# A change to a kernel

A Trainium2 kernel in raw Bass. Each change is traced through the code before it is run; then its result is given, and at the end why.

## The inputs

The reference program's inputs, by name, type and shape:

~~~text
L0_attn_x: float32 [2, 512, 512]
L0_attn_Wq: float32 [512, 512]
L0_attn_Wk: float32 [512, 128]
L0_attn_Wv: float32 [512, 128]
L0_attn_Wo: float32 [512, 512]
L0_ffn_w1q: float32 [1376, 128]
L0_ffn_a1: float32 [2, 512]
L0_ffn_b1: float32 [1376, 2]
L0_ffn_w3q: float32 [1376, 128]
L0_ffn_a3: float32 [2, 512]
L0_ffn_b3: float32 [1376, 2]
L0_ffn_w2q: float32 [512, 344]
L0_ffn_a2: float32 [2, 1376]
L0_ffn_b2: float32 [512, 2]
L1_attn_wq: float32 [512, 4096]
L1_attn_wk: float32 [512, 1024]
L1_attn_wv: float32 [512, 1024]
L1_attn_wo: float32 [4096, 512]
L1_ffn_w_gate_up: float32 [2752, 512]
L1_ffn_w_down: float32 [512, 1376]
~~~

## The kernel

This version passes the check below. Parts that the changes do not touch are left out, as marked.

~~~python
from contextlib import ExitStack
import concourse.bass as bass
from concourse import mybir
F32 = mybir.dt.float32
F32R = mybir.dt.float32r
BF16 = mybir.dt.bfloat16
ALU = mybir.AluOpType
ACT = mybir.ActivationFunctionType
AX_X = mybir.AxisListType.X
P = 128
B, T, D = 2, 512, 512
KT = D // P
NT = B * T // P
QT = T // P
NG, HPG = 8, 4
HD0, HD1 = 16, 128
FF = 1376
FQP = -(-(FF // 4) // P) * P
FH = 4 * FQP
R = 2
# ... lines 21 to 24 left out
J_ALL = 10
class LayerNorm:
    RING = 3
    INVERSES = 5
    def __init__(self, nc, m, ctx, name, banks, folded=False, fresh=False, stats=False, first=0, count=NT, ring=RING,
                 row=None, turns=None, wrap=NT, to=None, parted=None):
        sb = lambda n, shape: ctx.enter_context(nc.sbuf_tensor(f"{name}_{n}", shape, F32))
        sem = lambda n: m.once(nc.alloc_semaphore(f"{name}_{n}"))
        self.nc, self.m, self.folded, self.fresh = nc, m, folded, fresh
        self.first, self.count, self.ring, self.wrap = first, count, ring, wrap
        self.parted = parted or [range(first, first + count)]
# ... lines 36 to 39 left out
        self.row = row or sb("row", [P, ring, D])
        self.bank = turns or banks[0:ring]
# ... lines 42 to 48 left out
        self.turned, self.hi_done, self.lo_done = sem("turned"), sem("hi_done"), sem("lo_done")
# ... lines 50 to 60 left out
    def variances(self, dve, part=0):
        nc, m = self.nc, self.m
        tiles = self.parted[part]
        if self.stats:
            for t in tiles:
                if self.fresh:
                    dve.wait_ge(m.x_loaded[t], 16)
                last = nc.vector.bn_stats(m.stats[:, t, :], m.x[:, t, :])
            self.link(dve, last)
        for t in tiles:
            last = nc.vector.bn_aggr(self.mv[:, t, :], m.stats[:, t, :])
        self.link(dve, last)
        self.link(dve, nc.vector.tensor_scalar(self.mine(self.ve, part), self.mine(self.mv[:, :, 1], part), EPS, None, ALU.add))
        assert self.steps == self.moments + part * (self.moments + self.INVERSES)
    def inverses(self, dve, part=0):
        nc = self.nc
        ve, sd, y0, y1, y2, rstd = (self.mine(x, part) for x in (self.ve, self.sd, self.y0, self.y1, self.y2, self.rstd))
        dve.wait_ge(self.root, part + 1)
        self.link(dve, nc.vector.reciprocal(y0, sd))
        self.link(dve, nc.vector.tensor_tensor(y1, y0, y0, ALU.mult))
        self.link(dve, nc.vector.tensor_tensor(y2, y1, ve, ALU.mult))
        self.link(dve, nc.vector.tensor_scalar(y1, y2, -0.5, 1.5, ALU.mult, ALU.add))
        self.link(dve, nc.vector.tensor_tensor(rstd, y0, y1, ALU.mult))
    def all_tiles(self):
        return range(self.first, self.first + self.count)
    def tokens(self, t):
        at = (self.first + t) % self.wrap
        return slice(at * P, (at + 1) * P)
# ... lines 89 to 96 left out
    def rows(self, dve, t):
        nc, m = self.nc, self.m
        n = self.ring
        if t >= n:
            dve.wait_ge(self.turned, t - n + 1)
        x = self.first + t
        made = nc.vector.tensor_scalar(self.row[:, t % self.ring, :], m.x[:, x, :], self.mv[:, x, 0:1],
                                       self.rstd[:, x:x + 1], ALU.subtract, ALU.mult)
        if self.folded:
            made.then_inc(self.row_made, 1)
            dve.wait_ge(self.row_made, t + 1)
            made = nc.vector.tensor_reduce(self.quarter[:, t % self.ring, :],
                                           self.row[:, t % self.ring, :].rearrange("p (k n) -> p n k", k=KT), AX_X, ALU.add)
        made.then_inc(self.row_ready, 1)
    def low(self, dve, t):
        nc, m = self.nc, self.m
        dve.wait_ge(self.hi_done, t + 1)
        nc.vector.tensor_tensor(self.h_lo[:, :, self.tokens(t)],
                                self.bank[t % len(self.bank)][:, :].rearrange("p (k n) -> p k n", k=KT),
                                self.h_hi[:, :, self.tokens(t)].bitcast(F32), ALU.subtract).then_inc(self.lo_done, 1)
        if self.folded:
            dve.wait_ge(self.f_hi_done, t + 1)
            nc.vector.tensor_tensor(m.f_lo[:, self.tokens(t)], self.fbank[t % self.ring][:, 0:P],
                                    m.f_hi[:, self.tokens(t)].bitcast(F32), ALU.subtract).then_inc(self.lo_done, 1)
# ... lines 121 to 123 left out
    def high(self, act, t):
        nc, m = self.nc, self.m
        act.wait_ge(self.turned, t + 1)
        nc.scalar.activation(self.h_hi[:, :, self.tokens(t)],
                             self.bank[t % len(self.bank)][:, :].rearrange("p (k n) -> p k n", k=KT), ACT.Copy).then_inc(self.hi_done, 1)
        if self.folded:
            nc.scalar.activation(m.f_hi[:, self.tokens(t)], self.fbank[t % self.ring][:, 0:P],
                                 ACT.Copy).then_inc(self.f_hi_done, 1)
# ... lines 132 to 147 left out
NRAW = 6
NRAW_A = 5
def load_attention_piece(sp, m, inp, g, k):
# ... lines 151 to 156 left out
    src = inp[name].rearrange("(k p) n -> p k n", p=P)[:, :, col * P:(col + 1) * P]
# ... lines 158 to 164 left out
def load_feed_forward_piece(sp, m, inp, s, p):
    at, w = FF_TILES[s % len(FF_TILES)]
    if p == 2:
        src = inp["L1_down_t"][at:at + w, :]
    else:
        src = inp["L1_gate_up_t"].rearrange("(k p) n -> p k n", p=P)[:, :, FF * p + at:FF * p + at + w]
# ... lines 171 to 174 left out
def attention1(nc, m, inp, fresh, ahead):
# ... lines 176 to 179 left out
    NC = 6
# ... lines 181 to 185 left out
    LAST = 2 * NG - 1
    with ExitStack() as ctx:
        sb = lambda n, shape, dt=F32: ctx.enter_context(nc.sbuf_tensor(f"a1_{n}", shape, dt))
        ps = lambda n: ctx.enter_context(nc.psum_tensor(f"a1_{n}", [P, 512], F32))
        sem = lambda n: ctx.enter_context(nc.semaphore(f"a1_{n}"))
        w_hi, w_lo = sb("w_hi", [P, NC, KT, P], F32R), sb("w_lo", [P, NC, KT, P], F32R)
# ... lines 192 to 194 left out
        rot_a, rot_b = sb("rot_a", [P, 2, T]), sb("rot_b", [P, 2, T])
# ... lines 196 to 204 left out
        ln = LayerNorm(nc, m, ctx, "n2", score, fresh=fresh, stats=True, first=done, count=NT - done, row=prob[1])
        next_ln = LayerNorm(nc, m, ctx, "n3a", None, count=QT, ring=2, row=rot_a, turns=[xo[(XO_FIRST + XO_ALL * LAST + k) % 2] for k in LN_LAST])
        tables, stats_made = sem("tables"), sem("stats_made")
        scored, turned, pt_used, x_made, v_turned, outed = (sem(n) for n in (
            "scored", "turned", "pt_used", "x_made", "v_turned", "outed"))
        maxed, inverted, normed, ring_read, c_ready, rotated, v_ready, added = (
            sem(n) for n in ("maxed", "inverted", "normed", "ring_read", "c_ready", "rotated", "v_ready", "added"))
        exped, pt_hi_done, c_hi_done, v_read, p_hi_done, v_hi_done, w_hi_done, wo_hi_done = (sem(n) for n in (
            "exped", "pt_hi_done", "c_hi_done", "v_read", "p_hi_done", "v_hi_done", "w_hi_done", "wo_hi_done"))
        summed, p_ready, w_ready, wo_ready = (sem(n) for n in ("summed", "p_ready", "w_ready", "wo_ready"))
# ... lines 215 to 429 left out
        def _(dve):
# ... lines 431 to 439 left out
            def normalise(u, i, pair):
                dve.wait_ge(exped, 16 * u + 4 * i + 2 * (pair + 1))
                heads = slice(2 * pair, 2 * pair + 2)
# ... lines 443 to 448 left out
            def low(u, i, j):
                n = J_ALL * u + J_CUM[i] + j
                dve.wait_ge(pt_hi_done, n + 1)
                nc.vector.tensor_tensor(pt_lo[:, n % NPT, :], ring[n % 2][:, :],
                                        pt_hi[:, n % NPT, :].bitcast(F32), ALU.subtract).then_inc(ring_read, 1)
# ... lines 454 to 560 left out
        def _(act):
# ... lines 562 to 575 left out
            def high(u, i, j):
                n = J_ALL * u + J_CUM[i] + j
                act.wait_ge(turned, n + 1)
                if n >= NPT:
                    act.wait_ge(pt_used, n - NPT + 1)
                nc.scalar.activation(pt_hi[:, n % NPT, :], ring[n % 2][:, :], ACT.Copy).then_inc(pt_hi_done, 1)
# ... lines 582 to 605 left out
            def out_weights_high(g, h):
                slot, landed, count = piece(g, NC + h)
                act.wait_ge(landed, count)
                if g >= 1:
                    act.wait_ge(outed, (QT + HPG - 1) * (2 * g - 1) + QT + h)
                nc.scalar.activation(wo_hi[:, h, :], m.raw[:, slot, :], ACT.Copy).then_inc(wo_hi_done, 1)
# ... lines 612 to 621 left out
            for u in range(-1, 2 * NG):
                now, more = u >= 0, u + 1 < 2 * NG
                g, fresh_out = u // 2, now and u % 2 == 0
                late, early = u % 2 and 1 <= u < LAST, u % 2 == 0 and u + 2 < 2 * NG
# ... lines 626 to 704 left out
        def _(pool):
# ... lines 706 to 723 left out
            for u in range(-1, 2 * NG):
                g, more = u // 2, u + 1 < 2 * NG
                late, early = u % 2 and 1 <= u < LAST, u % 2 == 0 and u + 2 < 2 * NG
# ... lines 727 to 752 left out
                    weights_low(g + 1, 3)
                    weights_low(g + 1, 4)
# ... lines 755 to 772 stand in the diff
                                   m.k2[t][:, :, 0, :].bitcast(F32), ALU.subtract)
def project0(nc, m, inp, fresh):
    NQ, NKV = NG * HPG, NG
    QW, KW = NQ * HD0, NKV * HD0
    W = QW + 2 * KW
    LATE = NT - 1
    PARTS = [range(t, t + 2) for t in range(0, NT, 2)]
    w_v = inp["L0_qkv"].rearrange("(k p) n -> p k n", p=P)
    with ExitStack() as ctx:
        sb = lambda n, shape, dt=F32: ctx.enter_context(nc.sbuf_tensor(f"p0_{n}", shape, dt))
        ps = lambda n: ctx.enter_context(nc.psum_tensor(f"p0_{n}", [P, 512], F32))
# ... lines 784 to 802 stand in the diff
                sp.dma_start(m.x[:, first:first + count, :], m.x_in[:, first:first + count, :]).then_inc(m.x_loaded[first], 16)
            def load_w(k):
# ... lines 805 to 807 left out
            sp.dma_start(m.ident[:, :], inp["c_ident"]).then_inc(m.fetched, 16)
            for k in range(KT - 1):
                load_w(k)
            load_x(2, 2)
# ... lines 812 to 817 stand in the diff
            sp.dma_start(m.mask_t[:, :], inp["c_mask_t"]).then_inc(m.masks, 16)
# ... lines 819 to 829 stand in the diff
            ln.turn(pe, 1)
            for k in range(KT - 1):
                pe.wait_ge(w_hi_done, k + 1)
                for t in range(2):
                    if k == 0:
                        ln.wait(pe, t + 1)
                    for bank, cols in halves:
                        high_passes(t, bank, cols, k)
            for k in range(KT - 1):
                pe.wait_ge(w_ready, k + 1)
# ... lines 840 to 843 left out
            pe.wait_ge(w_hi_done, KT)
            for t in range(2):
                for bank, cols in halves:
                    high_passes(t, bank, cols, KT - 1)
            ln.turn(pe, 3)
            pe.wait_ge(w_ready, KT)
            for t in range(2):
                for bank, cols in halves:
# ... lines 852 to 867 stand in the diff
        @block.scalar
        def _(act):
# ... lines 870 to 876 stand in the diff
                nc.scalar.activation(w_hi[:, k, :], raw_w[:, k, :], ACT.Copy).then_inc(w_hi_done, 1)
            ln.roots(act, 0)
# ... lines 879 to 884 left out
            weights_high(3)
# ... lines 886 to 907 stand in the diff
                dve.wait_ge(hi_done, 2 * t + 2)
                query_low(nc, m, t, rot_a[:, t % 2, :]).then_inc(q_ready, 1)
            def fill(t):
                nc.vector.memset(m.vw[:, t, :, :, 0:3:2, HD0].bitcast(F32), 1.0)
                nc.vector.memset(m.vw[:, t, :, 1, 0:3:2, HD0 + 1:2 * HD0 + 1].bitcast(F32), 0.0)
                nc.vector.memset(m.q2[t][:, :, 3, :].bitcast(F32), 0.0)
            ln.variances(dve, 0)
# ... lines 915 to 920 left out
            fill(2)
            ln.low(dve, 1)
            for t in range(3, NT):
                fill(t)
            ln.variances(dve, 1)
            ln.inverses(dve, 1)
            ln.rows(dve, 2)
# ... lines 928 to 976 stand in the diff
    wo_v = inp["L0_attn_Wo"].rearrange("(k p) n -> p k n", p=P)
    NU = B * NG // 2
    PAIRS = NG // 2
    X2 = 2
    S_BANKS = [1, 2, 4, 4]
    M_ALL = X2 * J_ALL
    NS = 3
    NE, NP, NQ = 3, 4, 2
# ... lines 985 to 992 stand in the diff
    def live(u):
        return 0 <= u < NU
    done = m.hand_over()
    with ExitStack() as ctx:
        sb = lambda n, shape, dt=F32: ctx.enter_context(nc.sbuf_tensor(f"a0_{n}", shape, dt))
        ps = lambda n: ctx.enter_context(nc.psum_tensor(f"a0_{n}", [P, 512], F32))
        sem = lambda n: m.once(nc.alloc_semaphore(f"a0_{n}"))
        wo_hi, wo_lo = sb("wo_hi", [P, KT, D], F32R), sb("wo_lo", [P, KT, D], F32R)
        k_rows = sb("k_rows", [P, 2, X2, T], F32R)
# ... lines 1002 to 1012 left out
        qkbank, hbank, cbank = ps("qkbank"), ps("hbank"), ps("cbank")
        loaded, zeroed = sem("loaded"), sem("zeroed")
        late_rotated, late_summed, late_hi_done, late_ready = (sem(n) for n in (
# ... lines 1016 to 1021 left out
        m.w_hi_done, m.w_ready = nc.alloc_semaphore("f0_w_hi_done"), nc.alloc_semaphore("f0_w_ready")
# ... lines 1023 to 1026 left out
        keys_read, qm_read, score_read, parted, c_read, divided, head_ready, c_ready = (sem(n) for n in (
# ... lines 1028 to 1033 left out
        def _(sp):
            sp.dma_start(m.a_raw[:, :, :], inp["L0_a13"]).then_inc(m.a_loaded, 16)
            sp.dma_start(m.pick[:, :], inp["c_pick"]).then_inc(m.a_loaded, 16)
# ... lines 1037 to 1039 left out
            for g in range(4):
                sp.dma_start(b_raw[32 * g:32 * (g + 1), :], inp["L0_b13e"]).then_inc(m.b_loaded, 16)
# ... lines 1042 to 1045 left out
        def _(pe):
# ... lines 1047 to 1050 left out
            def claim_qkbank(reader, value):
                if emptied:
                    pe.wait_ge(*emptied.pop())
                emptied.append((reader, value))
# ... lines 1055 to 1057 left out
                    pe.wait_ge(score_read, count["score"] - NS)
                return score[(count["score"] - 1) % NS]
# ... lines 1060 to 1072 stand in the diff
                    return
                b, p, n = u // PAIRS, u % PAIRS, QT * u + i
                if again:
                    pe.wait_ge(parted, 2 * (n + 1))
                    claim_qkbank(qm_read, n + 1)
                else:
                    claim_qkbank(q_read, n + 1)
# ... lines 1080 to 1084 left out
            def scores(u, i, x, bank):
# ... lines 1086 to 1088 left out
                if x == 0 and bank == 0:
                    pe.wait_ge(q_read, QT * u + i + 1)
                    if i == 0:
# ... lines 1092 to 1097 stand in the diff
                    nc.tensor.matmul(out[:, 0:n], q_rows[:, bank, :], k_rows[:, u % 2, x, 0:n], start=True,
                                     stop=True).then_inc(scored, 1)
                    return
                for h in range(per):
                    nc.tensor.matmul(out[:, h * n:(h + 1) * n], q_rows[:, bank * per + h, :], k_rows[:, u % 2, x, 0:n],
# ... lines 1103 to 1143 left out
            def turn_tile(t):
                pe.wait_ge(head_ready, QT * (PAIRS * (t // QT + 1) - 1) + t % QT + 1)
                claim_qkbank(c_ready, t + 1)
                for k in range(KT):
                    heads = slice(k * P // HD0, (k + 1) * P // HD0)
# ... lines 1149 to 1162 left out
            def turn_rows(t):
                pe.wait_ge(next_ln.row_ready, t + 1)
                out = claim_score()
                for k in range(KT):
# ... lines 1167 to 1172 stand in the diff
                turn_queries(u - 1, 3, 1)
# ... lines 1174 to 1180 stand in the diff
                weigh(u - 1, 2, 1, 0)
                weigh(u - 1, 2, 0, 1)
# ... lines 1183 to 1274 left out
        def _(dve):
# ... lines 1276 to 1280 left out
            def maxima(u, i, x, bank):
# ... lines 1282 to 1284 left out
                if x == 0 and bank == 0 and QT * u + i >= 2:
                    dve.wait_ge(parted, 2 * (QT * u + i - 1))
                if per == 1:
                    if u == 0 and i == 2:
                        dve.wait_ge(zeroed, 3)
# ... lines 1290 to 1294 left out
            def read_keys(u):
                if not live(u):
                    return
# ... lines 1298 to 1307 stand in the diff
                n = QT * u + i
                dve.wait_ge(qm_turned, n + 1)
# ... lines 1310 to 1312 left out
                nc.vector.tensor_copy(q_max[:, n % NQ, :, :], qkbank[:, :].rearrange("p (h n) -> p h n", h=HPG)).then_inc(qm_read, 1)
# ... lines 1314 to 1321 left out
            def take_heads(u, i):
# ... lines 1323 to 1331 left out
                nc.vector.tensor_tensor(s, view[:, :, :, 0:HD0], s, ALU.add).then_inc(divided, 1)
# ... lines 1333 to 1335 left out
                to = head[:, t, at:at + X2 * HPG, :].rearrange("p (x h) n -> p h x n", x=X2)
                nc.vector.tensor_tensor(to, s, r.unsqueeze(3).to_broadcast([P, HPG, X2, HD0]), ALU.mult).then_inc(head_ready, 1)
            def low(t):
                dve.wait_ge(c_hi_done, t + 1)
                nc.vector.tensor_tensor(c_lo[:, t % 2, :, :], qkbank[:, :].rearrange("p (k n) -> p k n", k=KT),
                                        c_hi[:, t % 2, :, :].bitcast(F32), ALU.subtract).then_inc(c_ready, 1)
# ... lines 1342 to 1345 left out
            def make_row(t):
                if t:
                    dve.wait_ge(scored, turned_at[t - 1][1])
                nc.vector.tensor_scalar(next_ln.row[:, 0, :], m.x[:, t, :], next_ln.mv[:, t, 0:1], next_ln.rstd[:, t:t + 1],
                                        ALU.subtract, ALU.mult).then_inc(next_ln.row_ready, 1)
            def low_row(t):
                dve.wait_ge(next_ln.hi_done, t + 1)
                tok = next_ln.tokens(t)
                nc.vector.tensor_tensor(m.h_lo[:, :, tok], next_score()[:, :].rearrange("p (k n) -> p k n", k=KT),
                                        m.h_hi[:, :, tok].bitcast(F32), ALU.subtract).then_inc(score_read, 1)
            def low_rank_low():
# ... lines 1357 to 1368 stand in the diff
            for u in range(-1, NU + 1):
                first = 2 * (u - PAIRS - 1) if u in (PAIRS + 1, PAIRS + 2) else None
                tail = u == NU
                maxima(u, 1, 0, 1)
                maxima(u, 1, 1, 0)
                maxima(u, 1, 1, 1)
# ... lines 1375 to 1381 stand in the diff
                if first is not None:
                    low(first)
                maxima(u, 2, 0, 2)
                maxima(u, 2, 0, 3)
                if tail:
                    low(QT)
                take_heads(u - 1, 2)
                if tail:
# ... lines 1390 to 1392 left out
                    low(QT + 1)
                    add_tile(QT + 1)
                    low_row(3)
# ... lines 1396 to 1402 stand in the diff
                maxima(u, 2, 1, 3)
                if first is not None:
                    add_tile(first)
                if u == NU - 1:
                    next_ln.inverses(dve)
# ... lines 1408 to 1446 left out
        def _(act):
# ... lines 1448 to 1464 left out
            def high(u, i, x, j):
                if not live(u):
                    return
                mm = weight_at(u, i, x, j)
                act.wait_ge(exped, mm + 1)
                if mm >= NP:
                    act.wait_ge(weighed, mm - NP + 1)
                nc.scalar.activation(p_hi[:, mm % NP, :], prob[:, mm % NE, :], ACT.Copy).then_inc(p_hi_done, 1)
            def high_row(t):
# ... lines 1474 to 1476 left out
                nc.scalar.activation(m.h_hi[:, :, tok], out[:, :].rearrange("p (k n) -> p k n", k=KT),
                                     ACT.Copy).then_inc(next_ln.hi_done, 1)
            def gate_up_high(n):
                act.wait_ge(m.w_loaded[n], 16)
                nc.scalar.activation(gate_up_part(m.w_both[:, 0, :, :], n), gate_up_raw(m, n), ACT.Copy).then_inc(m.w_hi_done, 1)
            def low_rank_high():
                act.wait_ge(m.b_loaded, 16 * 4)
                nc.scalar.activation(m.b_st[:, :], b_raw, ACT.Copy).then_inc(m.b_hi_done, 1)
            def out_weights_high(k):
                act.wait_ge(loaded, 16)
                nc.scalar.activation(wo_hi[:, k, :], raw_wo[:, k, :], ACT.Copy).then_inc(wo_hi_done, 1)
# ... lines 1488 to 1494 stand in the diff
                if t >= 2:
                    act.wait_ge(projected, t - 1)
                nc.scalar.activation(c_hi[:, t % 2, :, :], qkbank[:, :].rearrange("p (k n) -> p k n", k=KT),
                                     ACT.Copy).then_inc(c_hi_done, 1)
            for u in range(-1, NU + 1):
                first = 2 * (u - PAIRS - 1) if u in (PAIRS + 1, PAIRS + 2) else None
                ahead = 2 * (u - PAIRS) if u in (PAIRS, PAIRS + 1) else None
# ... lines 1502 to 1506 left out
                    low_rank_high()
                    tile_high(QT + 3)
# ... lines 1509 to 1518 stand in the diff
                high(u, 0, 1, 0)
                if first is not None:
                    tile_high(first + 1)
                exponentials(u, 1, 0, 0)
                high(u, 1, 0, 0)
                if u == NU - 1:
# ... lines 1525 to 1532 stand in the diff
                high(u, 1, 1, 1)
                exponentials(u, 2, 0, 0)
                read_queries(u + 1, 0)
                high(u, 2, 0, 0)
                if u == NU - 1:
# ... lines 1538 to 1547 stand in the diff
                exponentials(u, 3, 0, 0)
                high(u, 2, 1, 2)
# ... lines 1550 to 1576 left out
        def _(pool):
            def put_maxima(u, i):
                if not live(u):
                    return
                n, t, at = QT * u + i, (u // PAIRS) * QT + i, X2 * HPG * (u % PAIRS)
                heads = m.q2[t][:, at:at + X2 * HPG, 3, :]
                both = nmax[:, i % 2, :, :].rearrange("p h x -> p (h x)")
                pool.wait_ge(score_read, scored_by[n])
# ... lines 1585 to 1592 stand in the diff
                    put_maxima(u, 2)
                if k == 7:
# ... lines 1595 to 1602 left out
                nc.gpsimd.tensor_tensor(p_lo[:, mm % NP, :], prob[:, mm % NE, :], p_hi[:, mm % NP, :].bitcast(F32),
                                        ALU.subtract).then_inc(p_ready, 1)
                if mm == LATE_SUM:
                    pool.wait_ge(late_rotated, 1)
                    nc.gpsimd.tensor_tensor(m.late_a, m.late_a, m.late_b, ALU.add).then_inc(late_summed, 1)
                if mm == LATE_LOW:
                    pool.wait_ge(late_hi_done, 2)
                    key_low(nc, m, NT - 1, m.late_a).then_inc(late_ready, 1)
                if mm in WO_LOW:
                    k = WO_LOW.index(mm)
                    pool.wait_ge(wo_hi_done, k + 1)
                    nc.gpsimd.tensor_tensor(wo_lo[:, k, :], raw_wo[:, k, :], wo_hi[:, k, :].bitcast(F32),
                                            ALU.subtract).then_inc(wo_ready, 1)
            for n in range(2):
                pool.wait_ge(m.w_hi_done, n + 1)
# ... lines 1618 to 1623 left out
def load_gate_up_part(sp, m, inp, n, loaded):
    src = inp["L0_w13_t"].rearrange("p (s n) -> p s n", s=2)
    sp.dma_start(gate_up_raw(m, n), gate_up_part(src, n)).then_inc(loaded, 16)
def feed_forward0(nc, m, inp, ahead):
# ... lines 1628 to 1635 left out
    with ExitStack() as ctx:
        sb = lambda n, shape, dt=F32: ctx.enter_context(nc.sbuf_tensor(f"f0_{n}", shape, dt))
        ps = lambda n: ctx.enter_context(nc.psum_tensor(f"f0_{n}", [P, 512], F32))
        sem = lambda n: m.once(nc.alloc_semaphore(f"f0_{n}"))
        w_hi, w_lo = m.w_both[:, 0, :, :], m.w_both[:, 1, :, :]
# ... lines 1641 to 1651 left out
        ln = LayerNorm(nc, m, ctx, "n1", out, first=QT, count=QT, ring=2)
# ... lines 1653 to 1664 left out
        p_hi_done, p_ready, summed, z_hi_done, z_ready, s_made, s_hi_done, s_read, downed, added, stats_made = (sem(n) for n in (
# ... lines 1666 to 1883 left out
        def _(pe):
# ... lines 1885 to 1904 left out
            def up_base(b, n, second):
                k, at = NM * b + n, tiles[n]
                bank = ubank if second else gate(b, k)
                tok, cols = slice(b * T, (b + 1) * T), slice(at, at + P)
# ... lines 1909 to 2000 left out
def feed_forward1(nc, m, inp, fresh, x_out):
# ... lines 2002 to 2004 left out
    with ExitStack() as ctx:
        sb = lambda n, shape, dt=F32: ctx.enter_context(nc.sbuf_tensor(f"f1_{n}", shape, dt))
        ps = lambda n: ctx.enter_context(nc.psum_tensor(f"f1_{n}", [P, 512], F32))
        sem = lambda n: ctx.enter_context(nc.semaphore(f"f1_{n}"))
        raw = m.raw
        w_hi, w_lo = sb("w_hi", [P, NRAW, 512], F32R), sb("w_lo", [P, NRAW, 512], F32R)
# ... lines 2011 to 2015 left out
        ln = LayerNorm(nc, m, ctx, "n3", out, fresh=fresh, stats=True, first=done, count=NT - done)
        w_hi_done, w_ready, gated, upped, silued, prodded, z_hi_done, z_ready, downed = (sem(n) for n in (
# ... lines 2018 to 2153 left out
def program(nc, inp, out, phases=("attn0", "ffn0", "attn1", "ffn1")):
    with ExitStack() as ctx:
        sb = lambda n, shape, dt=F32: ctx.enter_context(nc.sbuf_tensor(n, shape, dt))
        sem = lambda n: ctx.enter_context(nc.semaphore(n))
        m = Memory()
        m.x = sb("x", [P, NT, D])
        m.ident, m.mask_w = sb("ident", [P, P]), sb("mask_w", [P, T])
# ... lines 2161 to 2179 left out
        def stage(name):
            scope = ExitStack()
            return scope, lambda n, shape, dt=F32: scope.enter_context(nc.sbuf_tensor(n, shape, dt)), name == phases[0]
        def pieces(x, width):
            return [x[:, at:at + width] for at in range(0, x.shape[1], width)]
        QW, KW = NG * HPG * 4 * HD0, NG * 4 * HD0
# ... lines 2186 to 2190 left out
        if "attn0" in phases:
            scope, ssb, fresh = stage("attn0")
            with scope:
                m.q2 = [rows.rearrange("p (h s n) -> p h s n", s=4, n=HD0) for rows in query_rows]
                m.k2 = [rows.rearrange("p (g s n) -> p g s n", s=4, n=HD0) for rows in key_rows]
                m.vw = ssb("vw", [P, NT, NG // 2, 2, 3, 2 * HD0 + 1], F32R)
                m.head = ssb("head", [P, NT, NG * HPG, HD0])
                late = m.head[:, QT:NT, :, :].rearrange("p t h n -> p (t h n)")
                rows = (NG * HPG + NG) * HD0
                m.late_row, m.late_a, m.late_b = (late[:, k * rows:(k + 1) * rows] for k in range(3))
# ... lines 2201 to 2206 stand in the diff
                    project0(nc, m, inp, fresh)
                attend0(nc, m, inp)
        if "ffn0" in phases:
            scope, ssb, fresh = stage("ffn0")
            with scope:
                feed_forward0(nc, m, inp, "attn1" in phases)
# ... lines 2213 to 2241 left out
    same = ["L0_attn_x", "L0_attn_Wo", "L1_attn_wq", "L1_attn_wk", "L1_attn_wv", "L1_attn_wo"]
# ... lines 2243 to 2265 left out
def constants():
    import numpy as np
    ident = np.eye(P, dtype=np.float32)
    key, query = np.arange(P)[None, :], np.arange(P)[:, None]
    mask = np.where(key > query, np.float32(-1e30), np.float32(0))
    row = np.arange(P) % 32 // R
# ... lines 2272 to 2309 left out
~~~

## The check

Each version is built for the chip and then run in the instruction-level simulator with its race detector on. The run must end, and the outputs must be finite and agree with the reference within bounds. A version can fail by a data race, a semaphore race, a deadlock, NaN or inf, wrong values, a read of memory that it has not written, or a refusal by the build. The simulator fills memory that was never written with NaN and refuses most reads of bytes that still belong to an earlier tile.

## Change 1, to the kernel above

~~~diff
--- before.py
+++ after.py
@@ -755,18 +755,19 @@
 def twice(x):
     n = x.shape[1] // HD0
     return x.rearrange("p (h n) -> p h n", n=HD0).unsqueeze(2).to_broadcast([P, n, 2, HD0])
-def rotate_row(nc, m, t, row, rot_a, rot_b):
-    half, heads = HD0 // 2, (NG * HPG + NG)
-    table = lambda x, n: x[:, t % QT, :].unsqueeze(1).to_broadcast([P, n, half])
+def rotate_part(nc, m, t, row, rot_a, rot_b):
+    half, heads = HD0 // 2, row.shape[1] // HD0
+    table = lambda x, n: x[:, t % x.shape[1], :].unsqueeze(1).to_broadcast([P, n, half])
+    cos, sin, nsin = m.late_tables if t == NT - 1 else (m.cos0, m.sin0, m.nsin0)
     nc.vector.tensor_tensor(rot_a.rearrange("p (h n) -> p h n", n=half), row.rearrange("p (h n) -> p h n", n=half),
-                            table(m.cos0, 2 * heads), ALU.mult)
+                            table(cos, 2 * heads), ALU.mult)
     src = row.rearrange("p (h s n) -> p h s n", s=2, n=half)
     dst = rot_b.rearrange("p (h s n) -> p h s n", s=2, n=half)
-    nc.vector.tensor_tensor(dst[:, :, 0, :], src[:, :, 1, :], table(m.nsin0, heads), ALU.mult)
-    return nc.vector.tensor_tensor(dst[:, :, 1, :], src[:, :, 0, :], table(m.sin0, heads), ALU.mult)
+    nc.vector.tensor_tensor(dst[:, :, 0, :], src[:, :, 1, :], table(nsin, heads), ALU.mult)
+    return nc.vector.tensor_tensor(dst[:, :, 1, :], src[:, :, 0, :], table(sin, heads), ALU.mult)
 def query_low(nc, m, t, rotated):
-    return nc.vector.tensor_tensor(m.q2[t][:, :, 1, :], rotated[:, 0:NG * HPG * HD0].rearrange("p (h n) -> p h n", n=HD0),
-                                   m.q2[t][:, :, 0, :].bitcast(F32), ALU.subtract)
+    return nc.vector.scalar_tensor_tensor(m.q2[t][:, :, 1, :], rotated[:, 0:NG * HPG * HD0].rearrange("p (h n) -> p h n", n=HD0),
+                                          float(HD0) ** -0.5, m.q2[t][:, :, 0, :].bitcast(F32), ALU.mult, ALU.subtract)
 def key_low(nc, m, t, rotated):
     at = NG * HPG * HD0
     return nc.gpsimd.tensor_tensor(m.k2[t][:, :, 2, :], rotated[:, at:at + NG * HD0].rearrange("p (g n) -> p g n", n=HD0),
@@ -784,19 +785,17 @@
         sem = lambda n: m.once(nc.alloc_semaphore(f"p0_{n}"))
         raw_w = sb("raw_w", [P, KT, W])
         w_hi, w_lo = sb("w_hi", [P, KT, W], F32R), sb("w_lo", [P, KT, W], F32R)
-        row, rot_a = (sb(n, [P, 2, QW + KW]) for n in ("row", "rot_a"))
+        rot_a = sb("rot_a", [P, 2, QW + KW])
         rot_b = [m.late_a, m.late_b]
         ln_rows = m.head[:, 0:QT, :, :].rearrange("p t h n -> p (t h n)")[:, 0:LayerNorm.RING * D]
-        qbank, kvbank = [ps("qbank0"), ps("qbank1")], [ps("kvbank0"), ps("kvbank1")]
+        qbank, kvbank = [ps(f"qbank{k}") for k in range(3)], [ps(f"kvbank{k}") for k in range(2)]
         ln = LayerNorm(nc, m, ctx, "n0", [ps(f"turned{k}") for k in range(LayerNorm.RING)], fresh=fresh, wrap=QT, to=(m.h0_hi, m.h0_lo),
                        parted=PARTS, row=ln_rows.rearrange("p (r d) -> p r d", d=D))
         loaded, tables = [sem(f"loaded{k}") for k in range(KT)], sem("tables")
-        w_hi_done, w_ready, v_ready, made, read, rotated, summed, hi_done, q_ready, k_ready = (sem(n) for n in (
-            "w_hi_done", "w_ready", "v_ready", "made", "read", "rotated", "summed", "hi_done", "q_ready", "k_ready"))
+        w_hi_done, w_ready, v_read, v_ready, made, q_rotated, rotated, summed, hi_done, q_ready, k_ready = (sem(n) for n in (
+            "w_hi_done", "w_ready", "v_read", "v_ready", "made", "q_rotated", "rotated", "summed", "hi_done", "q_ready", "k_ready"))
         cast = sem("cast")
         block = ctx.enter_context(nc.Block())
-        def row_of(t):
-            return m.late_row if t == LATE else row[:, t % 2, :]
         @block.sync
         def _(sp):
             def load_x(first, count):
@@ -812,6 +811,8 @@
             load_w(KT - 1)
             for to, of in ((m.cos0, "c_cos0"), (m.sin0, "c_sin0"), (m.nsin0, "c_nsin0")):
                 sp.dma_start(to[:, :, :], inp[of]).then_inc(tables, 16)
+            for to, of in zip(m.late_tables, ("c_cos0", "c_sin0", "c_nsin0")):
+                sp.dma_start(to[:, :, :], inp[of][:, QT - 1:QT, :]).then_inc(tables, 16)
             load_x(4, 2)
             load_x(6, 2)
             sp.dma_start(m.mask[:, :], inp["c_mask"]).then_inc(m.masks, 16)
@@ -819,11 +820,11 @@
         @block.tensor
         def _(pe):
             def high_passes(t, bank, cols, k):
-                h, out = ln.tokens(t), bank[t % 2][:, 0:cols.stop - cols.start]
+                h, out = ln.tokens(t), bank[t % len(bank)][:, 0:cols.stop - cols.start]
                 nc.tensor.matmul(out, m.h0_hi[:, k, h], w_hi[:, k, cols], start=(k == 0), stop=False)
                 return nc.tensor.matmul(out, m.h0_lo[:, k, h], w_hi[:, k, cols], start=False, stop=False)
             def low_pass(t, bank, cols, k):
-                out = bank[t % 2][:, 0:cols.stop - cols.start]
+                out = bank[t % len(bank)][:, 0:cols.stop - cols.start]
                 return nc.tensor.matmul(out, m.h0_hi[:, k, ln.tokens(t)], w_lo[:, k, cols], start=False, stop=(k == KT - 1))
             halves = ((qbank, slice(0, QW)), (kvbank, slice(QW, W)))
             ln.turn(pe, 0)
@@ -852,16 +853,14 @@
                     low_pass(t, bank, cols, KT - 1).then_inc(made, 1)
             for t in range(2, NT):
                 ln.wait(pe, t + 1)
-                pe.wait_ge(read, 3 * (t - 1))
-                pe.wait_ge(v_ready, t - 1)
                 for bank, cols in halves:
-                    n = cols.stop - cols.start
+                    if bank is kvbank:
+                        pe.wait_ge(v_ready, t - 1)
+                    elif t >= 3:
+                        pe.wait_ge(q_rotated, t - 2)
                     for k in range(KT):
-                        h = ln.tokens(t)
-                        out = bank[t % 2][:, 0:n]
-                        nc.tensor.matmul(out, m.h0_hi[:, k, h], w_hi[:, k, cols], start=(k == 0), stop=False)
-                        nc.tensor.matmul(out, m.h0_hi[:, k, h], w_lo[:, k, cols], start=False, stop=False)
-                        last = nc.tensor.matmul(out, m.h0_lo[:, k, h], w_hi[:, k, cols], start=False, stop=(k == KT - 1))
+                        high_passes(t, bank, cols, k)
+                        last = low_pass(t, bank, cols, k)
                     last.then_inc(made, 1)
                 if t + 2 < NT:
                     ln.turn(pe, t + 2)
@@ -870,7 +869,8 @@
             def high(t):
                 act.wait_ge(summed, t + 1)
                 r = rot_a[:, t % 2, :]
-                nc.scalar.activation(m.q2[t][:, :, 0:4:2, :], twice(r[:, 0:QW]), ACT.Copy).then_inc(hi_done, 1)
+                nc.scalar.activation(m.q2[t][:, :, 0:4:2, :], twice(r[:, 0:QW]), ACT.Copy,
+                                     scale=float(HD0) ** -0.5).then_inc(hi_done, 1)
                 nc.scalar.activation(m.k2[t][:, :, 0:2, :], twice(r[:, QW:QW + KW]), ACT.Copy).then_inc(hi_done, 1)
             def weights_high(k):
                 act.wait_ge(loaded[k], 16)
@@ -886,22 +886,20 @@
             ln.high(act, 2)
             ln.high(act, 3)
             for t in range(NT):
-                if 4 <= t + 1 < NT:
-                    ln.high(act, t + 1)
-                if t >= 2:
-                    act.wait_ge(rotated, t - 1)
-                act.wait_ge(made, 2 * t + 1)
-                nc.scalar.activation(row_of(t)[:, 0:QW], qbank[t % 2][:, :], ACT.Copy,
-                                     scale=float(HD0) ** -0.5).then_inc(read, 1)
+                if t >= 1:
+                    high(t - 1)
                 act.wait_ge(made, 2 * t + 2)
-                nc.scalar.activation(row_of(t)[:, QW:QW + KW], kvbank[t % 2][:, 0:KW], ACT.Copy).then_inc(read, 1)
-                v = kvbank[t % 2][:, KW:2 * KW].rearrange("p (g x n) -> p g x n", x=2, n=HD0)
-                nc.scalar.activation(m.vw[:, t, :, 1, 0:3:2, 0:HD0], v, ACT.Copy)
-                nc.scalar.activation(m.vw[:, t, :, 0, 0:3:2, 0:HD0], v, ACT.Copy).then_inc(read, 1)
+                kv = kvbank[t % 2]
+                if t == LATE:
+                    nc.scalar.activation(m.late_row[:, 0:QW], qbank[t % 3][:, :], ACT.Copy)
+                    nc.scalar.activation(m.late_row[:, QW:QW + KW], kv[:, 0:KW], ACT.Copy)
+                v = kv[:, KW:2 * KW].rearrange("p (g x n) -> p g x n", x=2, n=HD0)
+                nc.scalar.activation(m.vw[:, t, :, 0, 0:3:2, 0:HD0], v, ACT.Copy)
+                nc.scalar.activation(m.vw[:, t, :, 1, 0:3:2, 0:HD0], v, ACT.Copy).then_inc(v_read, 1)
                 if t < 2:
                     ln.roots(act, t + 2)
-                if t >= 1:
-                    high(t - 1)
+                elif t + 2 < NT:
+                    ln.high(act, t + 2)
         @block.vector
         def _(dve):
             def low(t):
@@ -928,49 +926,55 @@
             ln.rows(dve, 3)
             ln.low(dve, 2)
             ln.low(dve, 3)
-            ln.variances(dve, 2)
-            ln.inverses(dve, 2)
-            dve.wait_ge(tables, 16 * 3)
+            dve.wait_ge(tables, 16 * 6)
             for t in range(NT):
-                if t == 1:
-                    ln.variances(dve, 3)
-                    ln.inverses(dve, 3)
-                if 4 <= t + 3 < NT:
+                if t < LATE:
+                    dve.wait_ge(made, 2 * t + 1)
+                    if t >= 2:
+                        dve.wait_ge(k_ready, t - 1)
+                        dve.wait_ge(q_ready, t - 1)
+                    rotate_part(nc, m, t, qbank[t % 3][:, :], rot_a[:, t % 2, 0:QW], rot_b[t % 2][:, 0:QW]).then_inc(q_rotated, 1)
+                if t >= 2:
+                    low(t - 1)
+                if t >= 2 and t + 3 < NT:
                     ln.rows(dve, t + 3)
-                if 4 <= t + 1 < NT:
-                    ln.low(dve, t + 1)
-                dve.wait_ge(read, 3 * t + 3)
+                dve.wait_ge(v_read, t + 1)
+                if t < LATE:
+                    rotate_part(nc, m, t, kvbank[t % 2][:, 0:KW], rot_a[:, t % 2, QW:QW + KW],
+                                rot_b[t % 2][:, QW:QW + KW]).then_inc(rotated, 1)
                 nc.vector.tensor_tensor(m.vw[:, t, :, 0, 0:3:2, HD0 + 1:2 * HD0 + 1],
                                         kvbank[t % 2][:, KW:2 * KW].rearrange("p (g x n) -> p g x n", x=2, n=HD0),
                                         m.vw[:, t, :, 0, 0:3:2, 0:HD0].bitcast(F32), ALU.subtract).then_inc(v_ready, 1)
-                if t < LATE:
-                    if t >= 2:
-                        dve.wait_ge(k_ready, t - 1)
-                        dve.wait_ge(q_ready, t - 1)
-                    rotate_row(nc, m, t, row_of(t), rot_a[:, t % 2, :], rot_b[t % 2]).then_inc(rotated, 1)
+                if t < 2:
+                    ln.variances(dve, t + 2)
+                    ln.inverses(dve, t + 2)
+                    if t == 0:
+                        ln.rows(dve, 4)
+                if t == 1:
+                    low(0)
+                elif 2 <= t and t + 2 < NT:
+                    ln.low(dve, t + 2)
                 if t == LATE - 1:
                     dve.wait_ge(m.masks, 16 * 2)
                     for to, of in ((m.ident_r, m.ident), (m.ident_b, m.ident), (m.mask_b, m.mask), (m.mask_t_b, m.mask_t)):
                         nc.vector.tensor_copy(to[:, :], of[:, :]).then_inc(cast, 1)
-                if t >= 1:
-                    low(t - 1)
         @block.gpsimd
         def _(pool):
             def fill(t):
                 nc.gpsimd.memset(m.k2[t][:, :, 3, :].bitcast(F32), 1.0)
                 nc.gpsimd.memset(m.vw[:, t, :, :, 1, :].bitcast(F32), 0.0)
-            fill(0)
-            fill(1)
+            for t in range(QT):
+                fill(t)
             for k in range(KT):
                 pool.wait_ge(w_hi_done, k + 1)
                 nc.gpsimd.tensor_tensor(w_lo[:, k, :], raw_w[:, k, :], w_hi[:, k, :].bitcast(F32),
                                         ALU.subtract).then_inc(w_ready, 1)
+            for t in range(QT, NT):
+                fill(t)
             for t in range(LATE):
                 pool.wait_ge(rotated, t + 1)
                 nc.gpsimd.tensor_tensor(rot_a[:, t % 2, :], rot_a[:, t % 2, :], rot_b[t % 2],
                                         ALU.add).then_inc(summed, 1)
-                if t < LATE - 1:
-                    fill(t + 2)
                 pool.wait_ge(hi_done, 2 * t + 2)
                 key_low(nc, m, t, rot_a[:, t % 2, :]).then_inc(k_ready, 1)
 def attend0(nc, m, inp):
@@ -985,8 +989,8 @@
     V1 = HD0 + 1
     VW = HD0 + V1
     QW, KW = NG * HPG * HD0, NG * HD0
-    LATE_SUM, LATE_LOW = 0, 3
-    WO_LOW = [M_ALL + 4, 2 * M_ALL + 4, 3 * M_ALL + 2, 3 * M_ALL + 5]
+    LATE_SUM, LATE_LOW = M_ALL + 2, M_ALL + 10
+    WO_LOW = [2 * M_ALL + 4, 2 * M_ALL + 13, 3 * M_ALL + 4, 3 * M_ALL + 13]
     VX = X2 * VW
     def weight_at(u, i, x, j):
         return M_ALL * u + i * (i + 1) + X2 * j + x
@@ -1060,13 +1064,15 @@
             def turn_keys(u):
                 if not live(u):
                     return
-                claim_qkbank(keys_read, 2 * (u + 1))
+                bank = qkbank if u else hbank
+                if u:
+                    claim_qkbank(keys_read, 2 * (u + 1))
                 if u == PAIRS:
                     pe.wait_ge(late_ready, 2)
                 b, p = u // PAIRS, u % PAIRS
                 for r in range(QT):
                     x = m.k2[b * QT + r][:, X2 * p:X2 * (p + 1), :, :].bitcast(F32)
-                    last = nc.tensor.transpose(qkbank[:, r * P:(r + 1) * P], x.rearrange("p g s n -> p (g s n)"), m.ident[:, :])
+                    last = nc.tensor.transpose(bank[:, r * P:(r + 1) * P], x.rearrange("p g s n -> p (g s n)"), m.ident[:, :])
                 last.then_inc(keys_turned, 1)
             def turn_queries(u, i, again):
                 if not live(u):
@@ -1092,6 +1098,8 @@
                         pe.wait_ge(keys_read, 2 * (u + 1))
                         if u == 0:
                             pe.wait_ge(zeroed, 2)
+                        if u == 1:
+                            pe.wait_ge(zeroed, 5)
                 out = claim_score()
                 scored_by[QT * u + i] = count["score"]
                 if per == 1:
@@ -1167,6 +1175,7 @@
                     last = nc.tensor.transpose(out[:, k * P:(k + 1) * P], next_ln.row[:, 0, k * P:(k + 1) * P], m.ident[:, :])
                 last.then_inc(scored, 1)
                 turned_at[t] = (out, count["score"])
+            turn_keys(0)
             for u in range(-1, NU + 1):
                 first = 2 * (u - PAIRS - 1) if u in (PAIRS + 1, PAIRS + 2) else None
                 tail = u == NU
@@ -1174,7 +1183,8 @@
                 weigh(u - 1, 1, 1, 1)
                 turned_scores(u - 1, 2, 0, 2)
                 turned_scores(u - 1, 2, 1, 2)
-                turn_keys(u)
+                if u:
+                    turn_keys(u)
                 weigh(u - 1, 2, 0, 0)
                 turn_back(u - 1, 1)
                 turned_scores(u - 1, 3, 0, 0)
@@ -1298,10 +1308,9 @@
                 dve.wait_ge(keys_turned, u + 1)
                 if u >= 2:
                     dve.wait_ge(t_scored, M_ALL * (u - 1))
-                elif u == 0:
-                    dve.wait_ge(zeroed, 2)
-                nc.vector.tensor_copy(k_rows[0:64, u % 2, 0, :], qkbank[0:64, :]).then_inc(keys_read, 1)
-                nc.vector.tensor_copy(k_rows[64:P, u % 2, 1, :], qkbank[64:P, :]).then_inc(keys_read, 1)
+                bank = qkbank if u else hbank
+                nc.vector.tensor_copy(k_rows[0:64, u % 2, 0, :], bank[0:64, :]).then_inc(keys_read, 1)
+                nc.vector.tensor_copy(k_rows[64:P, u % 2, 1, :], bank[64:P, :]).then_inc(keys_read, 1)
             def read_queries(u, i):
                 if not live(u):
                     return
@@ -1357,12 +1366,8 @@
                 dve.wait_ge(m.b_hi_done, 1)
                 at = m.b_st[64:96, :]
                 nc.vector.tensor_tensor(at, b_raw[64:96, :], at.bitcast(F32), ALU.subtract).then_inc(m.b_ready, 1)
-            nc.vector.memset(k_rows[64:P, :, 0, :].bitcast(F32), 0.0).then_inc(zeroed, 1)
-            nc.vector.memset(k_rows[0:64, :, 1, :].bitcast(F32), 0.0).then_inc(zeroed, 1)
             def late_rotate():
-                rotate_row(nc, m, NT - 1, m.late_row, m.late_a, m.late_b).then_inc(late_rotated, 1)
-                dve.wait_ge(late_rotated, 1)
-                nc.vector.memset(m.mask_w[:, 0:T - P], 0.0).then_inc(zeroed, 1)
+                rotate_part(nc, m, NT - 1, m.late_row, m.late_a, m.late_b).then_inc(late_rotated, 1)
             def late_low():
                 dve.wait_ge(late_hi_done, 1)
                 query_low(nc, m, NT - 1, m.late_a).then_inc(late_ready, 1)
@@ -1375,7 +1380,7 @@
                 if u == NU - 1:
                     dve.wait_ge(stats_made, QT)
                     next_ln.variances(dve)
-                if u == 0:
+                if u == 1:
                     late_rotate()
                 maxima(u, 2, 0, 0)
                 maxima(u, 2, 0, 1)
@@ -1396,7 +1401,7 @@
                     low(QT + 2)
                 read_queries(u, 1)
                 maxima(u, 2, 1, 0)
-                if u == 1:
+                if u == 2:
                     late_low()
                 maxima(u, 2, 1, 1)
                 maxima(u, 2, 1, 2)
@@ -1488,7 +1493,8 @@
             def late_high():
                 act.wait_ge(late_summed, 1)
                 r = m.late_a
-                nc.scalar.activation(m.q2[NT - 1][:, :, 0:4:2, :], twice(r[:, 0:QW]), ACT.Copy).then_inc(late_hi_done, 1)
+                nc.scalar.activation(m.q2[NT - 1][:, :, 0:4:2, :], twice(r[:, 0:QW]), ACT.Copy,
+                                     scale=float(HD0) ** -0.5).then_inc(late_hi_done, 1)
                 nc.scalar.activation(m.k2[NT - 1][:, :, 0:2, :], twice(r[:, QW:QW + KW]), ACT.Copy).then_inc(late_hi_done, 1)
             def tile_high(t):
                 act.wait_ge(c_turned, t + 1)
@@ -1509,10 +1515,8 @@
                 exponentials(u, 0, 0, 0)
                 read_queries(u, 3)
                 high(u, 0, 0, 0)
-                if 1 <= u < PAIRS:
-                    out_weights_high(u - 1)
-                if u == PAIRS - 1:
-                    out_weights_high(KT - 1)
+                if 2 <= u < PAIRS:
+                    out_weights_high(2 * u - 4)
                 if u == NU - 1:
                     next_ln.roots(act)
                 exponentials(u, 0, 1, 0)
@@ -1525,8 +1529,6 @@
                     high_row(0)
                 exponentials(u, 1, 1, 0)
                 high(u, 1, 1, 0)
-                if u == 0:
-                    late_high()
                 exponentials(u, 1, 0, 1)
                 high(u, 1, 0, 1)
                 exponentials(u, 1, 1, 1)
@@ -1538,10 +1540,14 @@
                     high_row(1)
                 exponentials(u, 2, 1, 0)
                 high(u, 2, 1, 0)
+                if u == 1:
+                    late_high()
                 exponentials(u, 2, 0, 1)
                 exponentials(u, 2, 1, 1)
                 high(u, 2, 0, 1)
                 high(u, 2, 1, 1)
+                if 2 <= u < PAIRS:
+                    out_weights_high(2 * u - 3)
                 exponentials(u, 2, 0, 2)
                 exponentials(u, 2, 1, 2)
                 high(u, 2, 0, 2)
@@ -1585,8 +1591,18 @@
                 nc.gpsimd.tensor_copy(heads[:, :, 0], both).then_inc(parted, 1)
                 pool.wait_ge(parted, 2 * n + 1)
                 nc.gpsimd.tensor_tensor(heads[:, :, 1], both, heads[:, :, 0].bitcast(F32), ALU.subtract).then_inc(parted, 1)
+            def zero_keys(n, before):
+                nc.gpsimd.memset(k_rows[64:P, n, 0, :].bitcast(F32), 0.0).then_inc(zeroed, 1)
+                pool.wait_ge(zeroed, before + 1)
+                nc.gpsimd.memset(k_rows[0:64, n, 1, :].bitcast(F32), 0.0).then_inc(zeroed, 1)
+                pool.wait_ge(zeroed, before + 2)
+            zero_keys(0, 0)
+            nc.gpsimd.memset(m.mask_w[:, 0:T - P], 0.0).then_inc(zeroed, 1)
             put_maxima(0, 0)
             put_maxima(0, 1)
+            pool.wait_ge(zeroed, 3)
+            pool.wait_ge(parted, 4)
+            zero_keys(1, 3)
             for mm in range(M_ALL * NU):
                 u, k = mm // M_ALL, mm % M_ALL
                 if k == 1:
@@ -2201,6 +2217,8 @@
                 tables, width = m.mask_w[:, P:T - P], QT * HD0 // 2
                 m.cos0, m.sin0, m.nsin0 = (tables[:, k * width:(k + 1) * width].rearrange("p (t n) -> p t n", t=QT)
                                            for k in range(3))
+                half = HD0 // 2
+                m.late_tables = [late[:, 3 * rows + k * half:3 * rows + (k + 1) * half].unsqueeze(1) for k in range(3)]
                 with ExitStack() as inner:
                     isb = lambda n, shape, dt=F32: inner.enter_context(nc.sbuf_tensor(n, shape, dt))
                     m.h0_hi, m.h0_lo = isb("h0_hi", [P, KT, QT * P], F32R), isb("h0_lo", [P, KT, QT * P], F32R)
~~~

### Trace

1. Hunks in order.
   - `rotate_part` replaces `rotate_row`. It takes any width and uses `m.late_tables` for tile 7. `query_low` becomes `scalar_tensor_tensor` with 0.25.
   - `project0` buffers: `row` is dropped, `qbank` grows to 3 banks, and the semaphores `v_read` and `q_rotated` replace `read`.
   - sync: three more table DMAs on `tables`.
   - PE: the waits become `v_ready` for kv and `q_rotated` for q.
   - ACT: `high` gains the scale, the copies to `row` go except for tile 7, and `ln.high(t + 2)` comes after the v copies.
   - DVE: the rotation reads PSUM and the loop is reordered. Pool: the fills are moved.
   - `attend0`: `LATE_SUM` and `LATE_LOW` become 22 and 30, and `WO_LOW` becomes 44, 53, 64, 73. `turn_keys(0)` is hoisted onto `hbank`. Zeroing moves to Pool with `zeroed` going to 5. The late work moves one unit later.
   - program: `m.late_tables` is placed in `late`.

2. Space. Banks in `project0`: 3 turned + 3 q + 2 kv = 8, exactly the 8 banks of 2 KiB that the Trainium skill's PSUM page gives. SBUF shrinks by `row`. In `late`, `rows` = 640, so `late_tables` covers columns 1920 to 1944 of 4·32·16 = 2048, past `late_b` (1280 to 1920). It fits and overlaps nothing.

3. Tables. `m.late_tables` is ordered cos, sin, nsin. The `zip` uses the same order and `rotate_part` unpacks the same order. Each piece is [P, 1, 8], matching `inp[of][:, QT - 1:QT, :]`, and `t % x.shape[1]` is 0. DVE waits for all 96 of the six DMAs, so no partial count is used. Are the bytes intact at u = 1? `take_heads` writes `head` tiles 4 and up only from u = 4. Closed for `take_heads`.

4. Operands of `rotate_part`. `qbank` is [P, 512], so 32 heads; the kv slice has 128 columns, so 8 heads. On these banks each instruction has one PSUM input and one SBUF table. A second PSUM input would read as zeros, but there is none. In `query_low`, 0.25·rotated − hi matches hi = round(0.25·rotated) from `scale=`; the scaling is by a power of two. The values agree.

5. Bank `qbank[t % 3]`. PE t = 2 takes bank 2 for the first time. At t = 3 it waits `q_rotated` 1, the rotation of tile 0 in bank 0. At t = 7 it waits 5, covering tile 4 in bank 1. ACT reads bank 1 at t = 7 after `made` 16, while DVE's last q read is tile 6 in bank 0. No two engines meet in a bank.

6. Bank `kvbank[t % 2]`. PE t = 2 waits `v_ready` 1. DVE increments that after both the key rotation and the v subtraction of tile 0, and DVE came after `v_read` 1, hence after ACT's reads. At t = 7 the wait is 6, tile 5. Does DVE read `m.vw[..., 0, ...]`, whose write no longer carries the increment? The incrementing activation comes second on ACT, a strict FIFO by the Trainium skill's PSUM page. The increment of a later instruction on one engine already stands for earlier ones here: three writes in the old `rotate_row` share one. That holds on the printed lines.

7. `rot_a` and `rot_b`. At t = 2 DVE waits `k_ready` 1 and `q_ready` 1. `low(0)` ran at the end of t = 1, so the wait is met. At t = 3 `q_ready` 2 needs `low(1)`, run in t = 2. At t = 6 `q_ready` 5 needs `low(4)`, run in t = 5. `low(6)` runs at t = 7. Tile t's sum waits `rotated`, incremented after the q part too.

8. Could the reordered loop deadlock? Iteration 0: ACT gives `v_read` 1, then roots of part 2; DVE does variances, then inverses of part 2, then `rows(4)`, which waits `turned` 2. Iteration 1: ACT `high(0)` needs `summed` 1, from `rotated` 1; DVE `low(0)` needs `hi_done` 2. Iteration 2: DVE `low(1)` needs ACT `high(1)` at the start of ACT's iteration 2. Then `rows(5)`, then `ln.low(4)`, which waits ACT's `ln.high(4)`, which waits PE's `turn(4)` after PE t = 2; row 4 exists since iteration 0. Iteration 5: `ln.low(7)` needs `turn(7)` at the end of PE t = 5; `rows(7)` was made at t = 4. The order of `variances` parts 0, 1, 2, 3 keeps its assert. No cycle.

9. `h0` slots wrap at 4. `ln.high(t + 2)` overwrites tile t − 2's slot, and ACT has already seen `made` 2t + 2. `ln.low(t + 2)` follows that through `hi_done`. Closed.

10. Pool fills touch `k2[..., 3, :]` and `vw[..., 1, :]`, slices no ACT or DVE line in this stage writes. Moving them changes no dependency.

11. `turn_keys(0)` on `hbank`. It claims no `qkbank`, so the first query claim pops nothing, which is right for an unused bank. DVE's `read_keys(0)` reads `hbank` too. When does PE next write `hbank`? Turned-back output comes after weights, hence after `scores(0, 0, 0, 0)`, which waits `keys_read` 2 on PE. Safe. From u = 1 the old claim holds. How stages hand over memory lies in left-out lines; cross-engine reuse existed there before.

12. Zeroing. Pool increments 1, 2 with a wait after each, then 3 for `mask_w`, then after `parted` 4 the values 4, 5. PE waits 2 at u = 0 and 5 at u = 1; DVE waits 3 before the wide mask at (0, 2). `put_maxima(0, 0)` needs scores that need only `zeroed` 2, so no cycle. The removed DVE wait is harmless: `read_keys` writes partitions 0–63 of x = 0 and 64–127 of x = 1, the memsets the other halves. Is `mask_w` still needed as tables? `late_rotate` now uses `late_tables`. Closed.

13. Late chain. DVE rotates at u = 1 after `maxima(1, 1, 1, 1)`; Pool sums at mm 22 = (1, 1, 0, 0), whose exponentials need those maxima. ACT's `late_high` follows `high(1, 2, 1, 0)`, mm 27, which waits `weighed` 24, fed by Pool up to mm 23. Pool mm 30 waits `late_hi_done` 2; DVE's `late_low` runs at u = 2. On PE `late_ready` 2 is needed only at `turn_keys(4)`. No cycle.

14. Output weights. ACT makes pieces 0, 1 at u = 2 and 2, 3 at u = 3, after mm 40, 49, 60, 69. Pool needs them at 44, 53, 64, 73. In order.

15. No fault is found. The riskiest access is DVE's rotation straight out of three rotating `qbank` banks, closed by `elif t >= 3: pe.wait_ge(q_rotated, t - 2)`. The remaining doubt is the hidden hand-over and the users of `hbank`. The forecast is a pass.

Verdict before the run: it passes the check (chance of passing: 80 in 100).

### Result

The version passed the check.

## Why change 1 passed

A near version failed with a data race:

~~~text
RaceCondition: Serialization hazard (Pool instruction with Q7 core 4 writing SBUF partitions 64-79 then Pool instruction with Q7 core 0 writing SBUF partitions 64-79): the earlier instruction is Pool instruction #46 and engine Pool is only synchronized with Pool instructions through #45 when the current instruction issues; two Q7 cores both reading, or both writing, the same 16 SBUF partitions at the same time can corrupt data and hang the Pool engine (seen on trn2 hardware). Make the Pool engine wait for the earlier instruction's completion before it issues the current one.
Earlier instruction:
[cut]
~~~

From that version to this one:

~~~diff
--- before.py
+++ after.py
@@ -1602,4 +1602,5 @@
             put_maxima(0, 1)
             pool.wait_ge(zeroed, 3)
+            pool.wait_ge(parted, 4)
             zero_keys(1, 3)
             for mm in range(M_ALL * NU):
~~~

The place most likely to break is the zeroing of `k_rows`, moved from DVE to Pool. `zero_keys` mixes start partitions: its first memset, on `k_rows[64:P, n, 0, :]`, starts at 64. Q7 cores are counted from the operand's start, so core 0 writes partitions 64-79 there, while in a full-height Pool instruction core 4 writes them.

The Trainium skill's GPSIMD page says consecutive Pool instructions are no barrier between cores. The message adds the deciding rule: two cores both writing the same 16 partitions need a completion wait between the instructions; it names partitions, not addresses, and the two instructions here write different tensors.

Just before `zero_keys(1, 3)`, `put_maxima(0, 1)` issues a copy and a full-height subtract. Its inner wait, `parted` at 2·1 + 1 = 3, covers the copy only; the subtract raises `parted` to 4. `pool.wait_ge(zeroed, 3)` covers the mask memset, not the subtract. The added `pool.wait_ge(parted, 4)` does.

The near version lacks only that line. Its message names core 4 against core 0 on partitions 64-79; instruction #46 is likely the subtract, since the message is cut. The first `zeroed` wait inside `zero_keys` does the same job after the memset that starts at 64, before any later full-height instruction; the two memsets themselves write disjoint halves. In its block no Pool instruction precedes `zero_keys(0, 0)`; the last one printed before it is the full-height `key_low` of `project0`, and the hand-over between the two is in left-out lines. Before the change these memsets ran on DVE, so no Q7 cores took part. The chip itself was not run.

The trace in hindsight. The forecast was right. Step 12 came closest: it counts "after `parted` 4 the values 4, 5" and checks semaphore values, partition halves and cycles correctly. It never asks why the wait stands there: the Q7 cores shift with a start at partition 64. The step 15 choice of riskiest access, the rotation from `qbank`, is closed by the line quoted, but the near version's fault lay in Pool.

Step 11 rests on left-out lines for the use of `hbank` after `turn_keys(0)`, and step 3 partly so for where `take_heads` writes. The pass settles both doubts, and that about the hand-over, for the simulator only.

To carry over. When memsets on part of the partitions move to Pool, map the Q7 cores from each operand's start partition, and check that a completion wait or a drain separates it from every neighbouring Pool instruction whose other cores write the same 16 partitions.
